# Start-up of the attention phase: order and staging buffers of the weight loads, and a modulation product split into two halves

A Trainium2 kernel in raw Bass, reviewed for correctness before it was run.

## The reference

~~~python
import numpy as np
import jax
import jax.numpy as jnp
def _softmax(x, axis=-1):
    return jax.nn.softmax(x, axis=axis)
def _gelu(x):
    return jax.nn.gelu(x, approximate=True)
def _silu(x):
    return jax.nn.silu(x)
def _sigmoid(x):
    return jax.nn.sigmoid(x)
def _layernorm(x, axis=-1, eps=1e-05):
    m = jnp.mean(x, axis=axis, keepdims=True)
    v = jnp.var(x, axis=axis, keepdims=True)
    return (x - m) / jnp.sqrt(v + eps)
def _scatter_add(tgt, idx, src, axis=0):
    return tgt.at[idx].add(src)
def _segment_sum(src, seg, n):
    return jax.ops.segment_sum(src, seg, n)
kernel_name = 'mk_adaln_d1_jaxref_r4_bb4f68'
def setup_inputs(seed: int=0):
    np.random.seed(seed)
    _w = jnp.asarray
    def _L0_attn_setup():
        import jax, jax.numpy as jnp
        import numpy as np
        B, N, D = (2, 2048, 256)
        H, Dh = (16, 64)
        P = H * Dh
        EPS = 1e-06
        DECAY_BIAS_SHIFT = 2.0
        def _elu_plus_one(x):
            return jax.nn.elu(x) + 1.0
        def _ssd_scan(q, k, v, a, eps):
            qT = jnp.moveaxis(q, 2, 0)
            kT = jnp.moveaxis(k, 2, 0)
            vT = jnp.moveaxis(v, 2, 0)
            aT = jnp.moveaxis(a, 2, 0)
            Bb, Hh, _, Dk = q.shape
            Dv = v.shape[-1]
            S0 = jnp.zeros((Bb, Hh, Dk, Dv), q.dtype)
            z0 = jnp.zeros((Bb, Hh, Dk), q.dtype)
            def step(carry, inp):
                S, z = carry
                qt, kt, vt, at = inp
                S = at[..., None, None] * S + kt[..., :, None] * vt[..., None, :]
                z = at[..., None] * z + kt
                num = jnp.einsum('bhk,bhkv->bhv', qt, S)
                den = jnp.einsum('bhk,bhk->bh', qt, z) + eps
                return ((S, z), num / den[..., None])
            _, outT = jax.lax.scan(step, (S0, z0), (qT, kT, vT, aT))
            return jnp.moveaxis(outT, 0, 2)
        key = jax.random.key(seed)
        ks = jax.random.split(key, 7)
        s_in = 1.0 / np.sqrt(D)
        s_out = 1.0 / np.sqrt(P)
        return {'x': jax.random.normal(ks[0], (B, N, D), jnp.float32), 'Wq': jax.random.normal(ks[1], (D, P), jnp.float32) * s_in, 'Wk': jax.random.normal(ks[2], (D, P), jnp.float32) * s_in, 'Wv': jax.random.normal(ks[3], (D, P), jnp.float32) * s_in, 'Wo': jax.random.normal(ks[4], (P, D), jnp.float32) * s_out, 'Wa': jax.random.normal(ks[5], (D, H), jnp.float32) * s_in, 'ba': jnp.zeros((H,), jnp.float32)}
    _L0_attn_in = _L0_attn_setup()
    def _L0_ffn_setup():
        import jax, jax.numpy as jnp
        import numpy as np
        B, S, D, E, K = (4, 512, 256, 8, 2)
        EPS, W_THRES, TEMP = (0.0001, 0.1, 1.0)
        key = jax.random.key(seed)
        k1, k2, k3, k4, k5 = jax.random.split(key, 5)
        x = jax.random.normal(k1, (B, S, D), dtype=jnp.float32)
        gate_W = jax.random.normal(k2, (D, E), dtype=jnp.float32) * 0.02
        gate_b = jnp.zeros((E,), dtype=jnp.float32)
        expert_W = jax.random.normal(k3, (E, D, D), dtype=jnp.float32) * 0.02
        expert_b = jnp.zeros((E, D), dtype=jnp.float32)
        return {'x': x, 'gate_W': gate_W, 'gate_b': gate_b, 'expert_W': expert_W, 'expert_b': expert_b}
    _L0_ffn_in = _L0_ffn_setup()
    _L0_c = _w((lambda *s: np.random.randn(*s).astype(np.float32) * 0.05)(8, 256))
    _L0_wmod = _w((lambda *s: np.random.randn(*s).astype(np.float32) * 0.05)(256, 6 * 256) * 256 ** (-0.5))
    _d = {'L0_attn_x': _L0_attn_in['x'], 'L0_attn_Wq': _L0_attn_in['Wq'], 'L0_attn_Wk': _L0_attn_in['Wk'], 'L0_attn_Wv': _L0_attn_in['Wv'], 'L0_attn_Wo': _L0_attn_in['Wo'], 'L0_attn_Wa': _L0_attn_in['Wa'], 'L0_attn_ba': _L0_attn_in['ba'], 'L0_ffn_gate_W': _L0_ffn_in['gate_W'], 'L0_ffn_gate_b': _L0_ffn_in['gate_b'], 'L0_ffn_expert_W': _L0_ffn_in['expert_W'], 'L0_ffn_expert_b': _L0_ffn_in['expert_b'], 'L0_c': _L0_c, 'L0_wmod': _L0_wmod}
    _x0 = _d['L0_attn_x']
    _d['L0_attn_x'] = jax.random.normal(jax.random.fold_in(jax.random.key(seed), 1), (8, 2048, 256), dtype=_x0.dtype)
    del _x0
    return _d
def reference(L0_attn_x, L0_attn_Wq, L0_attn_Wk, L0_attn_Wv, L0_attn_Wo, L0_attn_Wa, L0_attn_ba, L0_ffn_gate_W, L0_ffn_gate_b, L0_ffn_expert_W, L0_ffn_expert_b, L0_c, L0_wmod):
    def _L0_attn_ref(x, Wq, Wk, Wv, Wo, Wa, ba):
        import jax, jax.numpy as jnp
        import numpy as np
        B, N, D = (2, 2048, 256)
        H, Dh = (16, 64)
        P = H * Dh
        EPS = 1e-06
        DECAY_BIAS_SHIFT = 2.0
        def _elu_plus_one(x):
            return jax.nn.elu(x) + 1.0
        def _ssd_scan(q, k, v, a, eps):
            qT = jnp.moveaxis(q, 2, 0)
            kT = jnp.moveaxis(k, 2, 0)
            vT = jnp.moveaxis(v, 2, 0)
            aT = jnp.moveaxis(a, 2, 0)
            Bb, Hh, _, Dk = q.shape
            Dv = v.shape[-1]
            S0 = jnp.zeros((Bb, Hh, Dk, Dv), q.dtype)
            z0 = jnp.zeros((Bb, Hh, Dk), q.dtype)
            def step(carry, inp):
                S, z = carry
                qt, kt, vt, at = inp
                S = at[..., None, None] * S + kt[..., :, None] * vt[..., None, :]
                z = at[..., None] * z + kt
                num = jnp.einsum('bhk,bhkv->bhv', qt, S)
                den = jnp.einsum('bhk,bhk->bh', qt, z) + eps
                return ((S, z), num / den[..., None])
            _, outT = jax.lax.scan(step, (S0, z0), (qT, kT, vT, aT))
            return jnp.moveaxis(outT, 0, 2)
        b, n, _ = x.shape
        q = (x @ Wq).reshape(b, n, H, Dh).transpose(0, 2, 1, 3)
        k = (x @ Wk).reshape(b, n, H, Dh).transpose(0, 2, 1, 3)
        v = (x @ Wv).reshape(b, n, H, Dh).transpose(0, 2, 1, 3)
        q = _elu_plus_one(q)
        k = _elu_plus_one(k)
        a = jax.nn.sigmoid(x @ Wa + ba + DECAY_BIAS_SHIFT)
        a = a.transpose(0, 2, 1)
        out = _ssd_scan(q, k, v, a, EPS)
        out = out.transpose(0, 2, 1, 3).reshape(b, n, P)
        return out @ Wo
    def _L0_ffn_ref(x, gate_W, gate_b, expert_W, expert_b):
        import jax, jax.numpy as jnp
        import numpy as np
        B, S, D, E, K = (4, 512, 256, 8, 2)
        EPS, W_THRES, TEMP = (0.0001, 0.1, 1.0)
        scores = jnp.maximum((x @ gate_W + gate_b) / TEMP, EPS)
        p = jax.nn.softmax(scores, axis=-1)
        _, topk_idx = jax.lax.top_k(p, K)
        topk_mask = jax.nn.one_hot(topk_idx, E, dtype=p.dtype).sum(-2) > 0
        w = jnp.maximum(p, W_THRES)
        w_gather = jnp.take_along_axis(w, topk_idx, axis=-1)
        total = jax.lax.stop_gradient(w_gather.sum(-1, keepdims=True))
        w = w / total
        comb = jnp.where(topk_mask, w, jnp.zeros_like(w))
        y = jnp.einsum('bsd,edf->bsef', x, expert_W) + expert_b
        out = jnp.einsum('bsef,bse->bsf', y, comb) / K
        return out
    x = L0_attn_x
    mod = (_silu(L0_c) @ L0_wmod).reshape(L0_c.shape[0], 6, 1, -1)
    sa, ca, ga, sb, cb, gb = (mod[:, 0], mod[:, 1], mod[:, 2], mod[:, 3], mod[:, 4], mod[:, 5])
    ga = (2 * (ga >= 0) - 1) * jnp.maximum(jnp.abs(ga), 0.25)
    gb = (2 * (gb >= 0) - 1) * jnp.maximum(jnp.abs(gb), 0.25)
    h = _layernorm(x, axis=-1) * (1 + ca) + sa
    x = x + ga * _L0_attn_ref(h, L0_attn_Wq, L0_attn_Wk, L0_attn_Wv, L0_attn_Wo, L0_attn_Wa, L0_attn_ba)
    h = _layernorm(x, axis=-1) * (1 + cb) + sb
    x = x + gb * _L0_ffn_ref(h, L0_ffn_gate_W, L0_ffn_gate_b, L0_ffn_expert_W, L0_ffn_expert_b)
    return x
_drawn_inputs = setup_inputs
def setup_inputs(seed=0):
    import zlib
    import numpy as np
    out = dict(_drawn_inputs(seed))
    spreads = {'L0_attn_ba': (0.0, 2.0), 'L0_ffn_gate_b': (0.0, 0.453), 'L0_ffn_expert_b': (0.0, 0.8)}
    factors = {'L0_attn_Wq': 21.962, 'L0_attn_Wk': 7.636, 'L0_attn_Wa': 3.105}
    for name, (base, spread) in spreads.items():
        noise = np.random.default_rng([zlib.crc32(name.encode()), seed]).standard_normal(out[name].shape)
        drawn = base * np.exp(spread * noise) if base else spread * noise
        out[name] = jnp.asarray(drawn.astype(out[name].dtype))
    for name, factor in factors.items():
        out[name] = (out[name] * factor).astype(out[name].dtype)
    return out
~~~

## The kernel before

This version passed the check below.

Parts that the change does not touch are left out, as marked.

~~~python
import concourse.bass as bass
from concourse import mybir
from contextlib import ExitStack
F32 = mybir.dt.float32
F32R = mybir.dt.float32r
ALU = mybir.AluOpType
ACT = mybir.ActivationFunctionType
AX_X = mybir.AxisListType.X
BATCH, SEQ, D = 8, 2048, 256
HEADS, DH = 16, 64
P_DIM = HEADS * DH
EXPERTS = 8
LN_EPS = 1e-5
DEN_EPS = 1e-6
DECAY_BIAS_SHIFT = 2.0
SCORE_EPS, W_THRES = 1e-4, 0.1
TOP_K = 2
GATE_FLOOR = 0.25
CH = 128
CK = 64
SLICE = CH // 4
NCH = 4
GT = CH * NCH
NCK = GT // CK
NG = BATCH * SEQ // GT
GPB = SEQ // GT
KT = D // 128
PAIRS = HEADS // 2
PT = P_DIM // 128
VW = DH + 1
LO = 32
ROWS_B = 64
# ... lines 33 to 36 left out
def exists(T):
    return not isinstance(T, int) or 0 <= T < NG
def leads(T):
    return isinstance(T, int) and T == -1
def unit(T, u, ahead):
    Tn, p = (T, u + ahead) if u + ahead < PAIRS else (T + 1, u + ahead - PAIRS)
    return Tn, p, Tn * PAIRS + p
DENSE_JOBS = {(0, 0): ("h", 1, 0), (0, 1): ("wo", -1, 1), (1, 0): ("v", 0, 6), (1, 1): ("v", 0, 7), (2, 0): ("v", 1, 0),
# ... lines 45 to 75 left out
def adaln_block(nc, x, Wq, Wk, Wv, Wo, Wa, ba, gate_W, gate_b, expert_W, expert_b, c, wmod, out):
    tokens = x.rearrange("b (g c p) d -> (b g) p c d", p=CH, c=NCH)
    out_tokens = out.rearrange("b (g c p) d -> (b g) p c d", p=CH, c=NCH)
    x1_dram = nc.dram_tensor("x1_dram", [NG, CH, NCH, D], F32, kind="Internal").ap()
    rows_dram = nc.dram_tensor("rows_dram", [2, 2, PAIRS, 2, GT], F32, kind="Internal").ap()
    gates_dram = nc.dram_tensor("gates_dram", [2, BATCH, D], F32, kind="Internal").ap()
    with ExitStack() as keep:
        mod = keep.enter_context(nc.sbuf_tensor("mod", [128, 4, KT, BATCH], F32))
        ident = keep.enter_context(nc.sbuf_tensor("ident", [128, 128], F32))
        def psum(name, shape):
            return keep.enter_context(nc.psum_tensor(name, shape, F32))
# ... lines 87 to 90 left out
def attention_phase(nc, tokens, Wq, Wk, Wv, Wo, Wa, ba, c, wmod, x1_dram, gates_dram, rows_dram, mod, ident, bank):
    with ExitStack() as ctx:
        def sb(name, shape, dt=F32):
            return ctx.enter_context(nc.sbuf_tensor(name, shape, dt))
        def sem(name):
            return ctx.enter_context(nc.semaphore(name))
# ... lines 97 to 140 left out
        rden = sb("rden", [128, 2, NCH])
        o_sb = sb("o_sb", [128, NCH, 128])
        c_sb, c_e = h32[0:BATCH, 0, 0:D], h32[0:BATCH, 0, D:2 * D]
        gates = kd_sb[0:BATCH, :, :].rearrange("b c n -> b (c n)").rearrange("b (s d) -> b s d", s=2)
        gates_sign = o_sb[0:BATCH, :, :].rearrange("b c n -> b (c n)").rearrange("b (s d) -> b s d", s=2)
        Q, K, SCORES, EXTRA, NUM = bank[0][:, :], bank[1][:, :], *bank[2:]
        U_ODD, U_EVEN = EXTRA[:, 0, :], EXTRA[:, 1, :]
        KTR, S = SCORES[:, :, 0:GT // 2], SCORES[:, :, GT // 2:GT]
        HT = [K, SCORES[:, 1, :]]
        MODS, GATES = SCORES[:, 0, :], NUM[:, 0, :]
        KTR_S = SCORES[:, :, :].rearrange("p h (x t i) -> p h x t i", x=2, t=NCH)
        U = [(U_EVEN, U_ODD)[ch % 2][:, ch // 2 * VW:(ch // 2 + 1) * VW] for ch in range(NCK)]
        def o_bank(u):
            return SCORES[:, 0, :] if u else K
        wmod_loaded = sem("wmod_loaded"); small_loaded = sem("small_loaded"); w_loaded = [sem(f"w_loaded{i}") for i in range(5)]
        hi_split = sem("hi_split"); lo_split = sem("lo_split")
        consts_ready = sem("consts_ready"); ones_ready = sem("ones_ready"); fills = sem("fills")
        silu_e = sem("silu_e"); silu_step = sem("silu_step"); silu_ps = sem("silu_ps"); siluT_ready = sem("siluT_ready")
        mod_ps = sem("mod_ps"); mod_ready = sem("mod_ready"); gates_step = sem("gates_step")
        gates_stored = sem("gates_stored"); ga_loaded = sem("ga_loaded"); ba_ready = sem("ba_ready")
        x_loaded = sem("x_loaded"); res_loaded = sem("res_loaded"); x1_stored = sem("x1_stored")
        ln_step = sem("ln_step"); var_ready = sem("var_ready"); rstd_ready = sem("rstd_ready"); xn_ready = sem("xn_ready")
        hT_ps = sem("hT_ps"); h32_ready = sem("h32_ready"); h_hi_ready = sem("h_hi_ready"); h_lo_ready = sem("h_lo_ready")
        z_ps = sem("z_ps"); zb_ready = sem("zb_ready"); z_exp = sem("z_exp"); a_step = sem("a_step"); a_ready = sem("a_ready")
# ... lines 165 to 175 left out
        inter_ps = sem("inter_ps"); num_ps = sem("num_ps"); den_step = sem("den_step"); o_ready = sem("o_ready")
        oT_ps = sem("oT_ps"); oT32_ready = sem("oT32_ready"); oT_hi_ready = sem("oT_hi_ready"); oT_lo_ready = sem("oT_lo_ready")
        def wide(t, dims):
            return t.rearrange(f"p {dims} -> p ({dims})")
        v_flat = wide(v_sb[:, :, :, :], "c h v")
        p_flat = wide(p_sb[:, :, :, :, :], "a h t i")
        qk_flat, qs_flat, res_flat = qk_sb[:, CK:CK + 2 * GT], wide(qs_sb[:, :, :], "a n"), wide(x_res[:, :, :], "c d")
        wmod_part = [[p_flat[:, 0:3 * D], qk_flat[:, 0:3 * D]], [qs_flat[:, 0:3 * D], res_flat[:, 0:3 * D]]]
        W = KT * P_DIM
        WQ, WV, WK, WO0, WO1 = range(5)
        def kept(t, raw):
            return [(wide(t[:, i * (t.shape[1] // len(raw)):(i + 1) * (t.shape[1] // len(raw)), :], "k n"), r) for i, r in enumerate(raw)]
        big_w = [(w_hi["wq"], w_lo["wq"], [v_flat[:, 0:W]]), (w_hi["wv"], w_lo["wv"], [v_flat[:, W:2 * W]]),
                 (w_hi["wk"], w_lo["wk"], [p_flat, qk_flat]),
                 (wo_hi[:, 0:PT // 2, :], wo_lo[:, 0:PT // 2, :], [res_flat]),
                 (wo_hi[:, PT // 2:, :], wo_lo[:, PT // 2:, :], [qs_flat])]
        LOADS = [1, 8, 2, 1, 1]
        SPLIT_AT = {0: (WQ,), 1: (WV,), 3: (WK,), 4: (WO0, WO1)}
        SMALL = 3
        MOD_A = 4
        ROW_STORES = 7
        SECTION = [0, 1, 3, 4]
        def place(hd, ch):
            m = (ch - hd) % NCK
            return m % 2, m // 2
        def v_col(p, hd):
            return p // 4 * 8 + hd * 4 + p % 4
        block = ctx.enter_context(nc.Block())
        @block.sync
        def _(sp):
            wm = wmod.rearrange("(k p) n -> p k n", p=128)
            sp.dma_start(c_sb, c).then_inc(small_loaded, 16)
            sp.dma_start(ba_raw[:, :], ba.partition_broadcast(128)).then_inc(small_loaded, 16)
            sp.dma_start(wa[:, :, :], Wa.rearrange("(k p) n -> p k n", p=128)).then_inc(small_loaded, 16)
            sp.dma_start(x_in[:, :, :], tokens[0]).then_inc(x_loaded, 16)
            for half in range(2):
                for kt in range(KT):
                    sp.dma_start(wmod_part[half][kt], wm[:, kt, half * 3 * D:(half + 1) * 3 * D]).then_inc(wmod_loaded, 16)
            def load_weight(n, src):
                raws = big_w[n][2]
                rows = src.shape[0] // len(raws)
                for i, raw in enumerate(raws):
                    sp.dma_start(raw.rearrange("p (k n) -> p k n", n=src.shape[1]),
                                 src[i * rows:(i + 1) * rows].rearrange("(k p) n -> p k n", p=128)).then_inc(w_loaded[n], 16)
            load_weight(WQ, Wq)
            wv_heads = Wv.rearrange("(k p) (b q h d) -> k b h p q d", p=128, b=2, q=PAIRS // 2, h=2)
            for kt in range(KT):
                for half in range(2):
                    for hd in range(2):
                        at = kt * P_DIM + (half * 2 + hd) * (P_DIM // 4)
                        sp.dma_start(big_w[WV][2][0][:, at:at + P_DIM // 4].rearrange("p (q d) -> p q d", d=DH),
                                     wv_heads[kt, half, hd]).then_inc(w_loaded[WV], 16)
            sp.wait_ge(mod_ps, 1)
            load_weight(WK, Wk)
            load_weight(WO0, Wo[0:P_DIM // 2])
            load_weight(WO1, Wo[P_DIM // 2:])
            sp.wait_ge(gates_step, 4)
            sp.dma_start(gates_dram.rearrange("s b d -> b s d"), gates).then_inc(gates_stored, 16)
            sp.wait_ge(gates_stored, 16)
            sp.dma_start(ga[:, :, :], gates_dram[0].partition_broadcast(128)).then_inc(ga_loaded, 16)
            def store_rows(T, sT):
                dst = rows_dram[sT, 0].rearrange("q f (h t i) -> h f q t i", h=2, t=NCH)
                sp.wait_ge(a_row_ready, T + 1)
                src = [a_row[hd * PAIRS:(hd + 1) * PAIRS, :].rearrange("r (t f i) -> r t f i", f=2, i=CK) for hd in range(2)]
                sp.dma_start(dst[0, 0], src[0][:, :, 0, :]).then_inc(rows_stored, 16)
                sp.dma_start(dst[0, 1], src[0][:, :, 1, :]).then_inc(rows_stored, 16)
                sp.dma_start(dst[1, 0], src[1][:, :, 1, :]).then_inc(rows_stored, 16)
                sp.dma_start(dst[1, 1, :, 0:NCH - 1, :], src[1][:, 1:NCH, 0, :]).then_inc(rows_stored, 16)
                sp.dma_start(dst[1, 1, :, NCH - 1, :], src[1][:, 0, 0, :]).then_inc(rows_stored, 16)
# ... lines 245 to 249 left out
            def step(T, place_in_batch, u):
# ... lines 251 to 258 left out
                if u == 1 and exists(T):
                    if isinstance(T, int) and T == 0:
                        sp.wait_ge(lo_split, WO0 + 1)
                    after(sp, x1_stored, T * 16)
                    sp.dma_start(x_res[:, :, :], tokens[bass.ds(T, 1)].rearrange("g p c d -> (g p) c d"))\
# ... lines 264 to 288 left out
        def _(pool):
# ... lines 290 to 326 left out
            def add_residual(T, j):
# ... lines 328 to 330 left out
                rows = x_res[:, 2 * j:2 * j + 2, :]
                pool.tensor_tensor(rows, rows, xo[:, :, :], ALU.add).then_inc(x1_ready, 1)
            def step(T, place_in_batch, u):
                s = place_in_batch % 2
                n = T * PAIRS + u
                Ta, pa, a = unit(T, u, 3)
                na = pa % 2
                if u == 0 and exists(T - 1):
                    add_residual(T - 1, 0)
                if exists(T - 1) and (u == 1 or (u == 0 and not exists(T))):
                    add_residual(T - 1, 1)
                if exists(Ta):
                    if isinstance(Ta, int) and a == 0:
                        pool.wait_ge(lo_split, WO1 + 1)
                    pool.wait_ge(lam_loaded[na], (Ta * (PAIRS // 2) + pa // 2 + 1) * 32)
                    after(pool, inter_ps, a - 1)
                    pool.wait_ge(q_ready, a + 1)
# ... lines 348 to 352 left out
                    pool.wait_ge(oT32_ready, n + 1)
                    pool.wait_ge(oT_hi_ready, n + 1)
                    pool.tensor_tensor(oT_lo[:, u, :], oT32[:, :], oT_hi[:, u, :].bitcast(F32), ALU.subtract).then_inc(oT_lo_ready, 1)
                if u == 6 and exists(T + 2):
                    reciprocal_deviation(T + 2)
                    ln_apply(T + 2, (0, 1))
                if u == 7 and exists(T + 2):
                    ln_apply(T + 2, (2, 3))
                if leads(T) and u == 4:
                    pool.wait_ge(lo_split, WV + 1)
                    pool.memset(v_sb[:, :, :, DH:VW], 1.0).then_inc(ones_ready, 1)
            attention_steps(pool, step)
        @block.scalar
        def _(act):
            act.wait_ge(small_loaded, 16 * SMALL)
            act.activation(c_e, c_sb, ACT.Exp, scale=-1.0).then_inc(silu_e, 1)
            def split_weight(n):
                hi, _, raws = big_w[n]
                act.wait_ge(w_loaded[n], 16 * LOADS[n])
                for part, raw in kept(hi, raws):
                    ins = act.activation(part, raw, ACT.Copy)
                ins.then_inc(hi_split, 1)
            def v_out(T, half, t):
                act.wait_ge(v_ps, T * 8 + half * NCH + t + 1)
                hs = half * (HEADS // 2)
                act.activation(v_sb[:, t, hs:hs + HEADS // 2, 0:DH],
                               (Q if half == 1 and t == 3 else K)[:, :].rearrange("p (h d) -> p h d", d=DH), ACT.Copy).then_inc(v_ready, 1)
            def h_out(T, s):
                act.wait_ge(hT_ps, T * 2 + 2)
                act.wait_ge(mod_ready, 2)
                b = batch_row(T)
                for kt in range(KT):
                    act.activation(h32[:, kt, :], HT[kt][:, :], ACT.Identity, bias=mod[:, 0, kt, bass.ds(b, 1)],
                                   scale=mod[:, 1, kt, bass.ds(b, 1)]).then_inc(h32_ready, 1)
                for kt in range(KT):
                    act.wait_ge(h32_ready, T * 2 + kt + 1)
# ... lines 389 to 405 left out
            def step(T, place_in_batch, u):
                s = place_in_batch % 2
                n = T * PAIRS + u
                Ta, _, a = unit(T, u, 3)
                if exists(Ta):
                    exp_of_negative(a, K, k_sb, k_ps, k_neg, k_exp)
# ... lines 412 to 423 left out
                if not u:
                    output_copies()
                if leads(T):
                    for k in SPLIT_AT.get(u, ()):
                        split_weight(k)
                if u == 2 and exists(T + 1):
                    act.wait_ge(zb_ready, T + 2)
                    act.activation(a_tok[:, :, :], a_tok[:, :, :], ACT.Exp, scale=-1.0).then_inc(z_exp, 1)
                if exists(Ta):
                    if isinstance(Ta, int) and a == 0:
                        act.wait_ge(gates_stored, 16)
                    act.wait_ge(decay_ready, a + 1)
# ... lines 436 to 444 left out
        @block.tensor
        def _(pe):
            pe.wait_ge(consts_ready, 5)
            pe.wait_ge(silu_step, 3)
            for kt in range(KT):
                mm = pe.transpose(K[:, kt * BATCH:(kt + 1) * BATCH], c_e[:, kt * 128:(kt + 1) * 128],
                                  ident[0:BATCH, 0:BATCH])
            mm.then_inc(silu_ps, 1)
            pe.wait_ge(siluT_ready, 1)
            pe.wait_ge(wmod_loaded, 16 * 2 * KT)
            for m, sec in enumerate(SECTION):
                for kt in range(KT):
                    col = (m * KT + kt) * BATCH
                    cols = slice((sec % 3) * D + kt * 128, (sec % 3) * D + (kt + 1) * 128)
                    for k2 in range(KT):
                        pe.matmul(MODS[:, col:col + BATCH], wmod_part[sec // 3][k2][:, cols], silu_t[:, k2, :],
                                  start=(k2 == 0), stop=(k2 == KT - 1))
            for g in range(2):
                for k2 in range(KT):
                    mm = pe.matmul(GATES[0:BATCH, g * D:(g + 1) * D], silu_t[:, k2, :],
                                   wmod_part[g][k2][:, 2 * D:3 * D], start=(k2 == 0), stop=(k2 == KT - 1))
            mm.then_inc(mod_ps, 1)
            pe.wait_ge(mod_ready, 3)
            pe.wait_ge(gates_step, 3)
            def three_pass(dst, pairs):
                last = len(pairs) - 1
                for n, (s_hi, s_lo, m_hi, m_lo) in enumerate(pairs):
                    pe.matmul(dst, s_hi, m_hi, start=(n == 0), stop=False)
                    pe.matmul(dst, s_hi, m_lo, start=False, stop=False)
                    mm = pe.matmul(dst, s_lo, m_hi, start=False, stop=(n == last))
                return mm
            def project(Tn, sn, p, w, dst, done):
                h, l = h_hi[sn], h_lo[sn]
                cols = slice(p * 128, (p + 1) * 128)
                three_pass(dst[:, :], [(w_hi[w][:, kt, cols], w_lo[w][:, kt, cols], h[:, kt, 0:GT], l[:, kt, 0:GT])
                                       for kt in range(KT)]).then_inc(done, 1)
            def k_bank_free(T, u):
# ... lines 482 to 487 left out
                if u >= 3 and exists(T + 1):
                    pe.wait_ge(v_ready, T * 8 + 8 + u - 2)
            def q_bank_free(T, u):
                if u == 0 and exists(T - 1):
                    pe.wait_ge(wo_scaled, T * 2 - 1)
# ... lines 493 to 526 left out
            def v_job(T, s, half, t):
                n = T * 8 + half * NCH + t
                dst = Q if half == 1 and t == 3 else K
                if half == 1 and t == 2:
                    pe.wait_ge(oT_hi_ready, T * PAIRS + 1)
                    if exists(T + 1):
                        pe.wait_ge(h32_ready, T * 2 + 3)
                after(pe, v_ready, n - 1 if half == 1 and t == 3 else n)
                if isinstance(T, int) and T == 0 and n == 0:
                    pe.wait_ge(lo_split, WV + 1)
                pe.wait_ge(h_lo_ready, T * 2 + 2)
                for hd in range(2):
                    tok = slice(t * CH + hd * CK, (t + 1) * CH + hd * CK)
                    cols = slice((half * 2 + hd) * (P_DIM // 4), (half * 2 + hd + 1) * (P_DIM // 4))
                    mm = three_pass(dst[:, hd * D:(hd + 1) * D],
                                    [(h_hi[s][:, kt, tok], h_lo[s][:, kt, tok], w_hi["wv"][:, kt, cols],
                                      w_lo["wv"][:, kt, cols]) for kt in range(KT)])
                mm.then_inc(v_ps, 1)
            def wo_job(T, j):
                if j == 0:
                    pe.wait_ge(oT_lo_ready, T * PAIRS + PAIRS - 1)
                    if isinstance(T, int) and T == 0:
                        pe.wait_ge(lo_split, WO1 + 1)
                for pt in range(PT):
                    if j == 0 and pt == PT - 1:
                        pe.wait_ge(oT_lo_ready, T * PAIRS + PAIRS)
                    for i in range(2):
                        tok = slice((2 * j + i) * CH, (2 * j + i + 1) * CH)
                        dst = Q[:, i * D:(i + 1) * D]
                        pe.matmul(dst, oT_hi[:, pt, tok], wo_hi[:, pt, :], start=(pt == 0 and i == 0), stop=False)
# ... lines 557 to 571 left out
            def step(T, place_in_batch, u):
# ... lines 573 to 575 left out
                Tb, pb, b = unit(T, u, 2)
                Ta, pa, a = unit(T, u, 3)
                sa = s if u + 3 < PAIRS else 1 - s
                sc = s if u + 1 < PAIRS else 1 - s
                rows = [slice(i * CK, (i + 1) * CK) for i in range(2)]
                free = a if exists(Ta) or not isinstance(Ta, int) else max(0, min(a, NG * PAIRS))
                if exists(Ta):
                    pe.wait_ge(h_lo_ready, Ta * 2 + 2)
                    if isinstance(Ta, int) and a == 0:
                        pe.wait_ge(lo_split, WK + 1)
                    k_bank_free(T, u)
                    project(Ta, sa, pa, "wk", K, k_ps)
                    after(pe, q_ready, a)
                    q_bank_free(T, u)
                    project(Ta, sa, pa, "wq", Q, q_ps)
                if exists(Tc):
                    pe.wait_ge(qs_ready, c + 1)
                    pe.wait_ge(state_step, c * NCK + NCK - 1)
                    after(pe, o_ready, c)
                    pe.sem_inc(inputs_seen)
                    for ch in range(NCK):
                        state = carry[:, sc, pc, :] if ch == 0 else s_mid[:, pc % 2, ch - 1, :]
                        query = slice(ch * CK, (ch + 1) * CK)
                        for hd in range(2):
                            mm = pe.matmul(NUM[rows[ch % 2], hd, ch // 2 * VW:(ch // 2 + 1) * VW], qs_sb[rows[hd], pc % 2, query],
                                           state[rows[hd], :], start=(ch < 2), stop=False)
                    mm.then_inc(inter_ps, 1)
                if exists(Tb):
                    pe.wait_ge(kd_ready, b + 1)
                    if isinstance(Tb, int) and b == 0:
                        pe.wait_ge(ones_ready, 1)
                    pe.wait_ge(v_ready, Tb * 8 + (NCH if pb < PAIRS // 2 else 2 * NCH))
                    after(pe, state_step, b * NCK)
                    pe.sem_inc(inputs_seen)
                    for ch in range(NCK):
                        for hd in range(2):
                            half, t = place(hd, ch)
                            mm = pe.matmul(U[ch][rows[hd], :], kd_sb[rows[half], t, rows[hd]], v_sb[rows[half], t, v_col(pb, hd), :],
                                           start=True, stop=True)
                    mm.then_inc(u_ps, 1)
                if exists(Tc):
# ... lines 617 to 619 left out
                    for ch in range(NCK):
                        for hd in range(2):
                            half, t = place(hd, ch)
                            mm = pe.matmul(NUM[rows[ch % 2], hd, ch // 2 * VW:(ch // 2 + 1) * VW], p_sb[rows[half], pc % 2, hd, t, :],
                                           v_sb[rows[half], t, v_col(pc, hd), :], start=False, stop=(ch >= NCK - 2))
                    mm.then_inc(num_ps, 1)
                def transpose_o():
# ... lines 627 to 639 left out
                if u:
                    transpose_o()
                if exists(Ta):
                    pe.wait_ge(k_ready, a + 1)
                dense_job(T, s, u, 0)
                if dense_at(T, s, u, 1)[0]:
                    if exists(Ta):
                        pe.wait_ge(q_ready, a + 1)
                    else:
                        q_bank_free(T, u)
                dense_job(T, s, u, 1)
                if not u:
                    transpose_o()
                if exists(Ta):
                    pe.wait_ge(k_ready, a + 1)
                    pe.wait_ge(q_ready, a + 1)
                    after(pe, kd_ready, a)
                    after(pe, p_ready, a)
                    if u and exists(T):
                        pe.wait_ge(oT_hi_ready, n + 1)
                    if u == 0 and exists(T + 1):
                        pe.wait_ge(h32_ready, T * 2 + 4)
                    if isinstance(Ta, int) and a == 0:
                        pe.wait_ge(eye_ready, 1)
                    pe.sem_inc(inputs_seen)
                    for ch in range(NCK):
                        eye_q = qk_sb[:, 0:2 * (ch + 1) * CK].rearrange("p (x i) -> p x i", x=2)[:, :, 0:CK]
                        for hd in range(2):
                            half, t = place(hd, ch)
                            mm = pe.matmul(KTR_S[rows[half], hd, :, t, :], k_sb[rows[hd], ch * CK:(ch + 1) * CK], eye_q[rows[hd], :, :],
                                           start=True, stop=True)
                    mm.then_inc(s_ps, 1)
            attention_steps(pe, step)
        @block.vector
        def _(dve):
            dve.wait_ge(silu_e, 1)
            dve.tensor_scalar(c_e, c_e, 1.0, None, ALU.add).then_inc(silu_step, 1)
            dve.wait_ge(silu_step, 1)
            dve.reciprocal(c_e, c_e).then_inc(silu_step, 1)
            dve.wait_ge(silu_step, 2)
            dve.tensor_tensor(c_e, c_e, c_sb, ALU.mult).then_inc(silu_step, 1)
            dve.tensor_scalar(ba2[:, :].rearrange("p (h q) -> p q h", h=2), ba_raw[:, :].rearrange("p (q h) -> p q h", h=2),
                              DECAY_BIAS_SHIFT, None, ALU.add).then_inc(ba_ready, 1)
            dve.wait_ge(silu_ps, 1)
            dve.tensor_copy(silu_t[:, :, :], K[:, 0:KT * BATCH].rearrange("p (k b) -> p k b", b=BATCH))\
               .then_inc(siluT_ready, 1)
            dve.wait_ge(consts_ready, 5)
            dve.memset(a_cols[:, :, :], 0.0)
            def split_weight(n):
                hi, lo, raws = big_w[n]
                dve.wait_ge(hi_split, n + 1)
                for (low, raw), (high, _) in zip(kept(lo, raws), kept(hi, raws)):
                    ins = dve.tensor_tensor(low, raw, high.bitcast(F32), ALU.subtract)
                ins.then_inc(lo_split, 1)
            def wo_out(T, s, j):
                b = batch_row(T)
# ... lines 696 to 715 left out
            def z_out(T):
                dve.wait_ge(z_ps, T + 1)
                dve.wait_ge(ba_ready, 1)
                dve.tensor_tensor(a_tok[:, :, :], Q[:, 0:NCH * HEADS].rearrange("p (c h) -> p c h", h=HEADS),
                                  ba2[:, :].unsqueeze(1).to_broadcast([128, NCH, HEADS]), ALU.add).then_inc(zb_ready, 1)
            def sigmoid_step(T, k):
                if k == 0:
                    dve.wait_ge(z_exp, T + 1)
                    dve.tensor_scalar(a_tok[:, :, :], a_tok[:, :, :], 1.0, None, ALU.add).then_inc(a_step, 1)
                if k == 1:
                    dve.wait_ge(a_step, T * 2 + 1)
# ... lines 727 to 733 left out
            def decay_products(T):
# ... lines 735 to 737 left out
                dve.tensor_tensor_scan(lam_row[:, :], a_row[:, :], Q[ROWS_B:ROWS_B + HEADS, :], 0.0,
                                       ALU.mult, ALU.add).then_inc(lam_row_ready, 1)
            def dense_out(T, s, u, part):
                job, of, so, k = dense_at(T, s, u, part)
# ... lines 742 to 747 left out
            def chain(Tb, place_b, sb_, pb, b):
# ... lines 749 to 754 left out
                for ch in range(NCK):
# ... lines 756 to 759 left out
                    dve.scalar_tensor_tensor(dst, src, lam_bc[nb][:, (ch + 1) * CK - 1:(ch + 1) * CK], U[ch],
                                             ALU.mult, ALU.add).then_inc(state_step, 1)
            def step(T, place_in_batch, u):
                s = place_in_batch % 2
# ... lines 764 to 770 left out
                if exists(Ta):
                    dve.wait_ge(k_exp, a + 1)
                    dve.scalar_tensor_tensor(k_sb, K[:, :], 1.0, k_sb, ALU.add, ALU.max).then_inc(k_ready, 1)
                    dve.wait_ge(q_exp, a + 1)
                    dve.scalar_tensor_tensor(q_sb, Q[:, :], 1.0, q_sb, ALU.add, ALU.max).then_inc(q_ready, 1)
                if exists(Ta):
                    after(dve, p_ready, a)
                    dve.wait_ge(a_loaded[na], (Ta * (PAIRS // 2) + pa // 2 + 1) * 32)
                    dve.tensor_tensor_scan(decay[:, :, :, :].rearrange("p h t i -> p (h t i)"), a_bc[na][:, :],
                                           eye8[:, :, :].rearrange("p c i -> p (c i)"), 0.0, ALU.mult, ALU.add).then_inc(decay_ready, 1)
                if exists(Tb):
                    chain(Tb, place_b, sb_, pb, b)
                if u != 7:
                    dense_out(T, s, u, 1)
                if leads(T):
                    for k in SPLIT_AT.get(u, ()):
                        split_weight(k)
                if exists(Tc):
                    dve.wait_ge(num_ps, c + 1)
                    num = NUM[:, :, 0:NCH * VW].rearrange("p h (c v) -> p h c v", v=VW)
                    after(dve, oT_ps, c)
                    dve.tensor_scalar(den[:, :, :].unsqueeze(3), num[:, :, :, DH:VW], DEN_EPS, None, ALU.add)\
                       .then_inc(den_step, 1)
                    dve.wait_ge(den_step, 2 * c + 1)
# ... lines 795 to 800 left out
                if u == 2 and exists(T + 1):
                    sigmoid_step(T + 1, 0)
                if exists(Ta):
                    dve.wait_ge(decay_ready, a + 1)
                    dve.wait_ge(kd_ready, a + 1)
# ... lines 806 to 808 left out
                    sigmoid_step(T + 1, 1)
                    sigmoid_step(T + 1, 2)
                if 2 <= u < 2 + NCH and exists(T + 2):
                    ln_stats(T + 2, u - 2)
                    if u == 1 + NCH:
                        ln_variance(T + 2)
            for ch in range(NCH):
                ln_stats(0, ch)
            ln_variance(0)
            dve.wait_ge(mod_ps, 1)
            mods = MODS[:, 0:MOD_A * KT * BATCH].rearrange("p (m k b) -> p m k b", k=KT, b=BATCH)
            for m in range(MOD_A):
                dve.tensor_scalar(mod[:, m, :, :], mods[:, m, :, :], float(m % 2), None, ALU.add)\
                   .then_inc(mod_ready, 1)
            g_ps = GATES[0:BATCH, :].rearrange("b (s d) -> b s d", s=2)
            dve.tensor_scalar(gates_sign, g_ps, 0.0, 2.0, ALU.is_ge, ALU.mult).then_inc(gates_step, 1)
            dve.tensor_scalar(gates, g_ps, -1.0, None, ALU.mult).then_inc(gates_step, 1)
            dve.wait_ge(gates_step, 2)
            dve.scalar_tensor_tensor(gates, g_ps, GATE_FLOOR, gates, ALU.max, ALU.max).then_inc(gates_step, 1)
            dve.wait_ge(gates_step, 3)
            dve.scalar_tensor_tensor(gates, gates_sign, -1.0, gates, ALU.add, ALU.mult).then_inc(gates_step, 1)
            attention_steps(dve, step)
def expert_phase(nc, x1_dram, gates_dram, gate_W, gate_b, expert_W, expert_b, out_tokens, mod, ident, bank):
    EW = EXPERTS * D
    EB = 512 // D
    BLOCKS = 2 * EXPERTS // EB
    EB_ROWS = 2 * LO + EXPERTS
    BLOCK_ADDS = 2 * EB
    with ExitStack() as ctx:
        def sb(name, shape, dt=F32):
            return ctx.enter_context(nc.sbuf_tensor(name, shape, dt))
        def sem(name):
            return ctx.enter_context(nc.semaphore(name))
# ... lines 842 to 846 left out
        gbias = sb("gbias", [128, EXPERTS])
        gb = sb("gb", [128, BATCH, D])
        rank = sb("rank", [128, EXPERTS])
        half_neg2 = sb("half_neg2", [128, NCH])
# ... lines 851 to 868 left out
        Y = bank[0:2] + [bank[2][:, i, :] for i in range(2)]
        HT, GATE, BIAS = bank[3][:, 0, :], bank[3][:, 1, :], [bank[4][:, i, :] for i in range(2)]
# ... lines 871 to 882 left out
        ROUTE = 20
        ROUTE_BLOCK = 3
        ADDS = BLOCKS * BLOCK_ADDS
# ... lines 886 to 919 left out
        def _(pool):
# ... lines 921 to 923 left out
            for e in range(EXPERTS):
                pool.memset(rank[:, e:e + 1], float(EXPERTS - e)).then_inc(fills, 1)
            pool.wait_ge(fills, 3 + EXPERTS)
            def result(T, s, pair):
# ... lines 928 to 935 left out
                pool.wait_ge(scaled, T * 2 + pair + 1)
                pool.tensor_tensor(rows, rows, a, ALU.add).then_inc(result_ready, 1)
            def group(T, s):
                if exists(T):
# ... lines 940 to 953 left out
        def _(act):
# ... lines 955 to 962 left out
            def group(T, s):
# ... lines 964 to 977 left out
                for kt in range(KT):
                    act.wait_ge(hT_ps, Tn * 2 + kt + 1)
                    act.activation(h32[:, kt, :], HT[:, :], ACT.Identity, bias=mod[:, 2, kt, bass.ds(b, 1)],
                                   scale=mod[:, 3, kt, bass.ds(b, 1)]).then_inc(h32_ready, 1)
                    act.wait_ge(h32_ready, Tn * 2 + kt + 1)
                    act.activation(h_hi[sn][:, kt, :], h32[:, kt, :], ACT.Copy).then_inc(h_hi_ready, 1)
# ... lines 984 to 997 left out
        def _(pe):
            def y_block(T, s, j):
# ... lines 1000 to 1002 left out
                if isinstance(T, int) and T == 0 and pair == 0:
                    pe.wait_ge(lo_split, q + 1)
                for i in range(2):
                    y = Y[2 * (j % 2) + i]
# ... lines 1007 to 1065 left out
        def _(dve):
# ... lines 1067 to 1069 left out
            def split_low(q):
                dve.wait_ge(hi_split, q + 1)
                dve.tensor_tensor(piece(ew_lo, q), piece(ew_raw, q), piece(ew_hi, q).bitcast(F32), ALU.subtract)\
                   .then_inc(lo_split, 1)
            def add(T, s, m):
                j, k = m // BLOCK_ADDS, m % BLOCK_ADDS
                pair, q = j // (BLOCKS // 2), j % (BLOCKS // 2)
# ... lines 1077 to 1085 left out
                dve.scalar_tensor_tensor(a, y[:, (k // 2) * D:(k // 2 + 1) * D], comb[s % 2][:, 2 * pair + i, e:e + 1], a,
                                         ALU.mult, ALU.add).then_inc(y_added, 1)
            def ln_stats(Tn, xs, ch):
                if ch == 0:
# ... lines 1090 to 1105 left out
            def route(Tn, sn, between):
# ... lines 1107 to 1148 left out
                dve.wait_ge(comb_ready, Tn + 1)
                dve.tensor_copy(cols[0], comb[sn][:, :, :]).then_inc(comb_hi, 1)
                dve.tensor_copy(cols[2], comb[sn][:, :, :]).then_inc(comb_split, 1)
                dve.wait_ge(comb_hi, Tn + 1)
                dve.tensor_tensor(cols[1], comb[sn][:, :, :], cols[0].bitcast(F32), ALU.subtract).then_inc(comb_split, 1)
            def group(T, s):
                def adds(m0, m1):
# ... lines 1156 to 1189 left out
_INS = ["L0_attn_x", "L0_attn_Wq", "L0_attn_Wk", "L0_attn_Wv", "L0_attn_Wo", "L0_attn_Wa", "L0_attn_ba",
        "L0_ffn_gate_W", "L0_ffn_gate_b", "L0_ffn_expert_W", "L0_ffn_expert_b", "L0_c", "L0_wmod"]
_OUTS = [((BATCH, SEQ, D), "float32")]
def kernel(**inputs):
# ... lines 1194 to 1199 left out
    for name in _INS:
        a = _np.ascontiguousarray(inputs[name])
        arrays[f"in_{name}_dram"] = a
        args.append(nc.dram_tensor(f"in_{name}_dram", a.shape, _mybir.dt.from_np(a.dtype), kind="ExternalInput").ap())
    for i, (shape, dtype) in enumerate(_OUTS):
        dt = _mybir.dt.from_np(_np.dtype(dtype))
        args.append(nc.dram_tensor(f"out_{i}_dram", shape, dt, kind="ExternalOutput").ap())
# ... lines 1207 to 1211 left out
~~~

## The change

The start-up is reordered so that the first layer norm's transposes and scale-and-shift no longer wait for all of `wmod`. The modulation is computed in two halves with separate load semaphores. The first half feeds the attention's `h`, and the second runs on the tensor engine behind the first transposes. Wv and Wk are loaded and split early through the unused `v_sb`. Wq is staged in `ga` until the gates need that space, so no projection weight has to wait for a `wmod` buffer to drain.

~~~diff
--- before.py
+++ after.py
@@ -146,14 +146,14 @@
         Q, K, SCORES, EXTRA, NUM = bank[0][:, :], bank[1][:, :], *bank[2:]
         U_ODD, U_EVEN = EXTRA[:, 0, :], EXTRA[:, 1, :]
         KTR, S = SCORES[:, :, 0:GT // 2], SCORES[:, :, GT // 2:GT]
         HT = [K, SCORES[:, 1, :]]
-        MODS, GATES = SCORES[:, 0, :], NUM[:, 0, :]
+        MODS, GATES = [NUM[:, 1, :], SCORES[:, 0, :]], NUM[:, 0, :]
         KTR_S = SCORES[:, :, :].rearrange("p h (x t i) -> p h x t i", x=2, t=NCH)
         U = [(U_EVEN, U_ODD)[ch % 2][:, ch // 2 * VW:(ch // 2 + 1) * VW] for ch in range(NCK)]
         def o_bank(u):
             return SCORES[:, 0, :] if u else K
-        wmod_loaded = sem("wmod_loaded"); small_loaded = sem("small_loaded"); w_loaded = [sem(f"w_loaded{i}") for i in range(5)]
+        wmod_loaded = [sem(f"wmod_loaded{i}") for i in range(2)]; small_loaded = sem("small_loaded"); w_loaded = [sem(f"w_loaded{i}") for i in range(5)]
         hi_split = sem("hi_split"); lo_split = sem("lo_split")
         consts_ready = sem("consts_ready"); ones_ready = sem("ones_ready"); fills = sem("fills")
         silu_e = sem("silu_e"); silu_step = sem("silu_step"); silu_ps = sem("silu_ps"); siluT_ready = sem("siluT_ready")
         mod_ps = sem("mod_ps"); mod_ready = sem("mod_ready"); gates_step = sem("gates_step")
@@ -181,17 +181,18 @@
         p_flat = wide(p_sb[:, :, :, :, :], "a h t i")
         qk_flat, qs_flat, res_flat = qk_sb[:, CK:CK + 2 * GT], wide(qs_sb[:, :, :], "a n"), wide(x_res[:, :, :], "c d")
         wmod_part = [[p_flat[:, 0:3 * D], qk_flat[:, 0:3 * D]], [qs_flat[:, 0:3 * D], res_flat[:, 0:3 * D]]]
         W = KT * P_DIM
-        WQ, WV, WK, WO0, WO1 = range(5)
+        WV, WK, WQ, WO0, WO1 = range(5)
         def kept(t, raw):
             return [(wide(t[:, i * (t.shape[1] // len(raw)):(i + 1) * (t.shape[1] // len(raw)), :], "k n"), r) for i, r in enumerate(raw)]
-        big_w = [(w_hi["wq"], w_lo["wq"], [v_flat[:, 0:W]]), (w_hi["wv"], w_lo["wv"], [v_flat[:, W:2 * W]]),
-                 (w_hi["wk"], w_lo["wk"], [p_flat, qk_flat]),
+        ga_flat = wide(ga[:, :, :], "b d")
+        big_w = [(w_hi["wv"], w_lo["wv"], [v_flat[:, 0:W]]), (w_hi["wk"], w_lo["wk"], [v_flat[:, W:2 * W]]),
+                 (w_hi["wq"], w_lo["wq"], [ga_flat]),
                  (wo_hi[:, 0:PT // 2, :], wo_lo[:, 0:PT // 2, :], [res_flat]),
                  (wo_hi[:, PT // 2:, :], wo_lo[:, PT // 2:, :], [qs_flat])]
-        LOADS = [1, 8, 2, 1, 1]
-        SPLIT_AT = {0: (WQ,), 1: (WV,), 3: (WK,), 4: (WO0, WO1)}
+        LOADS = [8, 1, 1, 1, 1]
+        SPLIT_AT = {0: (WQ,), 4: (WO0, WO1)}
         SMALL = 3
         MOD_A = 4
         ROW_STORES = 7
         SECTION = [0, 1, 3, 4]
@@ -207,32 +208,35 @@
             sp.dma_start(c_sb, c).then_inc(small_loaded, 16)
             sp.dma_start(ba_raw[:, :], ba.partition_broadcast(128)).then_inc(small_loaded, 16)
             sp.dma_start(wa[:, :, :], Wa.rearrange("(k p) n -> p k n", p=128)).then_inc(small_loaded, 16)
             sp.dma_start(x_in[:, :, :], tokens[0]).then_inc(x_loaded, 16)
-            for half in range(2):
+            def load_mods(half):
                 for kt in range(KT):
-                    sp.dma_start(wmod_part[half][kt], wm[:, kt, half * 3 * D:(half + 1) * 3 * D]).then_inc(wmod_loaded, 16)
+                    sp.dma_start(wmod_part[half][kt], wm[:, kt, half * 3 * D:(half + 1) * 3 * D]).then_inc(wmod_loaded[half], 16)
+            load_mods(0)
             def load_weight(n, src):
                 raws = big_w[n][2]
                 rows = src.shape[0] // len(raws)
                 for i, raw in enumerate(raws):
                     sp.dma_start(raw.rearrange("p (k n) -> p k n", n=src.shape[1]),
                                  src[i * rows:(i + 1) * rows].rearrange("(k p) n -> p k n", p=128)).then_inc(w_loaded[n], 16)
-            load_weight(WQ, Wq)
             wv_heads = Wv.rearrange("(k p) (b q h d) -> k b h p q d", p=128, b=2, q=PAIRS // 2, h=2)
             for kt in range(KT):
                 for half in range(2):
                     for hd in range(2):
                         at = kt * P_DIM + (half * 2 + hd) * (P_DIM // 4)
                         sp.dma_start(big_w[WV][2][0][:, at:at + P_DIM // 4].rearrange("p (q d) -> p q d", d=DH),
                                      wv_heads[kt, half, hd]).then_inc(w_loaded[WV], 16)
-            sp.wait_ge(mod_ps, 1)
             load_weight(WK, Wk)
+            load_mods(1)
+            load_weight(WQ, Wq)
+            sp.wait_ge(mod_ps, 2)
             load_weight(WO0, Wo[0:P_DIM // 2])
             load_weight(WO1, Wo[P_DIM // 2:])
             sp.wait_ge(gates_step, 4)
             sp.dma_start(gates_dram.rearrange("s b d -> b s d"), gates).then_inc(gates_stored, 16)
             sp.wait_ge(gates_stored, 16)
+            sp.wait_ge(lo_split, WQ + 1)
             sp.dma_start(ga[:, :, :], gates_dram[0].partition_broadcast(128)).then_inc(ga_loaded, 16)
             def store_rows(T, sT):
                 dst = rows_dram[sT, 0].rearrange("q f (h t i) -> h f q t i", h=2, t=NCH)
                 sp.wait_ge(a_row_ready, T + 1)
@@ -358,9 +362,9 @@
                     ln_apply(T + 2, (0, 1))
                 if u == 7 and exists(T + 2):
                     ln_apply(T + 2, (2, 3))
                 if leads(T) and u == 4:
-                    pool.wait_ge(lo_split, WV + 1)
+                    pool.wait_ge(lo_split, WK + 1)
                     pool.memset(v_sb[:, :, :, DH:VW], 1.0).then_inc(ones_ready, 1)
             attention_steps(pool, step)
         @block.scalar
         def _(act):
@@ -371,8 +375,10 @@
                 act.wait_ge(w_loaded[n], 16 * LOADS[n])
                 for part, raw in kept(hi, raws):
                     ins = act.activation(part, raw, ACT.Copy)
                 ins.then_inc(hi_split, 1)
+            split_weight(WV)
+            split_weight(WK)
             def v_out(T, half, t):
                 act.wait_ge(v_ps, T * 8 + half * NCH + t + 1)
                 hs = half * (HEADS // 2)
                 act.activation(v_sb[:, t, hs:hs + HEADS // 2, 0:DH],
@@ -450,23 +456,24 @@
                 mm = pe.transpose(K[:, kt * BATCH:(kt + 1) * BATCH], c_e[:, kt * 128:(kt + 1) * 128],
                                   ident[0:BATCH, 0:BATCH])
             mm.then_inc(silu_ps, 1)
             pe.wait_ge(siluT_ready, 1)
-            pe.wait_ge(wmod_loaded, 16 * 2 * KT)
-            for m, sec in enumerate(SECTION):
-                for kt in range(KT):
-                    col = (m * KT + kt) * BATCH
-                    cols = slice((sec % 3) * D + kt * 128, (sec % 3) * D + (kt + 1) * 128)
-                    for k2 in range(KT):
-                        pe.matmul(MODS[:, col:col + BATCH], wmod_part[sec // 3][k2][:, cols], silu_t[:, k2, :],
-                                  start=(k2 == 0), stop=(k2 == KT - 1))
-            for g in range(2):
+            def modulation(half):
+                pe.wait_ge(wmod_loaded[half], 16 * KT)
+                for m, sec in enumerate(SECTION):
+                    if sec // 3 != half:
+                        continue
+                    for kt in range(KT):
+                        col = (m * KT + kt) * BATCH
+                        cols = slice((sec % 3) * D + kt * 128, (sec % 3) * D + (kt + 1) * 128)
+                        for k2 in range(KT):
+                            pe.matmul(MODS[half][:, col:col + BATCH], wmod_part[half][k2][:, cols], silu_t[:, k2, :],
+                                      start=(k2 == 0), stop=(k2 == KT - 1))
                 for k2 in range(KT):
-                    mm = pe.matmul(GATES[0:BATCH, g * D:(g + 1) * D], silu_t[:, k2, :],
-                                   wmod_part[g][k2][:, 2 * D:3 * D], start=(k2 == 0), stop=(k2 == KT - 1))
-            mm.then_inc(mod_ps, 1)
-            pe.wait_ge(mod_ready, 3)
-            pe.wait_ge(gates_step, 3)
+                    mm = pe.matmul(GATES[0:BATCH, half * D:(half + 1) * D], silu_t[:, k2, :],
+                                   wmod_part[half][k2][:, 2 * D:3 * D], start=(k2 == 0), stop=(k2 == KT - 1))
+                mm.then_inc(mod_ps, 1)
+            modulation(0)
             def three_pass(dst, pairs):
                 last = len(pairs) - 1
                 for n, (s_hi, s_lo, m_hi, m_lo) in enumerate(pairs):
                     pe.matmul(dst, s_hi, m_hi, start=(n == 0), stop=False)
@@ -532,9 +539,9 @@
                     if exists(T + 1):
                         pe.wait_ge(h32_ready, T * 2 + 3)
                 after(pe, v_ready, n - 1 if half == 1 and t == 3 else n)
                 if isinstance(T, int) and T == 0 and n == 0:
-                    pe.wait_ge(lo_split, WV + 1)
+                    pe.wait_ge(lo_split, WK + 1)
                 pe.wait_ge(h_lo_ready, T * 2 + 2)
                 for hd in range(2):
                     tok = slice(t * CH + hd * CK, (t + 1) * CH + hd * CK)
                     cols = slice((half * 2 + hd) * (P_DIM // 4), (half * 2 + hd + 1) * (P_DIM // 4))
@@ -584,8 +591,12 @@
                     if isinstance(Ta, int) and a == 0:
                         pe.wait_ge(lo_split, WK + 1)
                     k_bank_free(T, u)
                     project(Ta, sa, pa, "wk", K, k_ps)
+                    if isinstance(Ta, int) and a == 0:
+                        pe.wait_ge(lo_split, WQ + 1)
+                        q_bank_free(T, 3)
+                        q_bank_free(T, 4)
                     after(pe, q_ready, a)
                     q_bank_free(T, u)
                     project(Ta, sa, pa, "wq", Q, q_ps)
                 if exists(Tc):
@@ -649,9 +660,14 @@
                         q_bank_free(T, u)
                 dense_job(T, s, u, 1)
                 if not u:
                     transpose_o()
+                if leads(T) and u == 0:
+                    modulation(1)
                 if exists(Ta):
+                    if isinstance(Ta, int) and a == 0:
+                        pe.wait_ge(mod_ready, 4)
+                        pe.wait_ge(gates_step, 4)
                     pe.wait_ge(k_ready, a + 1)
                     pe.wait_ge(q_ready, a + 1)
                     after(pe, kd_ready, a)
                     after(pe, p_ready, a)
@@ -814,13 +830,18 @@
                         ln_variance(T + 2)
             for ch in range(NCH):
                 ln_stats(0, ch)
             ln_variance(0)
-            dve.wait_ge(mod_ps, 1)
-            mods = MODS[:, 0:MOD_A * KT * BATCH].rearrange("p (m k b) -> p m k b", k=KT, b=BATCH)
-            for m in range(MOD_A):
-                dve.tensor_scalar(mod[:, m, :, :], mods[:, m, :, :], float(m % 2), None, ALU.add)\
-                   .then_inc(mod_ready, 1)
+            def modulation(half):
+                dve.wait_ge(mod_ps, half + 1)
+                mods = MODS[half][:, 0:MOD_A * KT * BATCH].rearrange("p (m k b) -> p m k b", k=KT, b=BATCH)
+                for m in range(half * 2, half * 2 + 2):
+                    dve.tensor_scalar(mod[:, m, :, :], mods[:, m, :, :], float(m % 2), None, ALU.add)\
+                       .then_inc(mod_ready, 1)
+            modulation(0)
+            split_weight(WV)
+            split_weight(WK)
+            modulation(1)
             g_ps = GATES[0:BATCH, :].rearrange("b (s d) -> b s d", s=2)
             dve.tensor_scalar(gates_sign, g_ps, 0.0, 2.0, ALU.is_ge, ALU.mult).then_inc(gates_step, 1)
             dve.tensor_scalar(gates, g_ps, -1.0, None, ALU.mult).then_inc(gates_step, 1)
             dve.wait_ge(gates_step, 2)
~~~

## The check

The check is the build for the chip, then a run in the instruction-level simulator with its race detector on. The run must end, and the outputs must be finite and agree with the reference within bounds. The ways it can end:

A. it passes
B. a data race: two accesses to the same memory (SBUF, PSUM or DRAM) that nothing orders, a PSUM bank conflict among them
C. a semaphore race: a wait that different increments can meet, or an increment or clear that is not ordered with a wait and can change what the wait sees
D. deadlock or hang: instructions wait on each other for ever, whether the build finds the cycle, the simulator stops, or the run times out
E. NaN or inf turns up in an output or on the way
F. wrong values: finite, but they differ from the reference by more than the check allows
G. a read of memory that was never written or still holds another tile's data, or an access out of bounds
H. the build refuses the kernel: no space, an operand or instruction that the hardware rules do not allow, or a check of the builder such as low-precision accumulation
I. the chip stops the program with an error

## The review, before the run

**Most at risk: a cycle at start-up.** DVE now blocks in `modulation(1)` on `mod_ps` 2 before its first step. PE raises that only at T=-1, u=0, after the `h` job.
- At T=-1, u=0 the units `Ta`, `Tb` and `Tc` are all -1, and `("wo", -1, 1)` refers to group -2. Only the `h` transposes of group 0 run first.
- Those transposes need Pool's normalised tile, which needs `ln_variance(0)`. DVE issues that before both modulation halves.
- `modulation(0)` needs only `silu_t` and `wmod_loaded[0]`. ACT's early splits need only DMAs.
- SP issues Wv, Wk, the second `wmod` half and Wq before `sp.wait_ge(mod_ps, 2)`.
- SP's new wait for `lo_split` 3 is met by DVE at u=0, which needs nothing from SP's steps. No cycle is found.

**Counts.**
- `wmod_loaded[half]` gets 2×16 against `16 * KT` = 32.
- Wv has 8 loads and the others one each, which matches `LOADS = [8, 1, 1, 1, 1]`.
- ACT and DVE both split in the order WV, WK, WQ, WO0, WO1, so `hi_split` and `lo_split` run 1 to 5 in index order.
- `mod_ps` reaches 2, `mod_ready` 4 and `gates_step` 4. Each is raised by one engine in order.
- `h_out` waits for `mod_ready` 2, which is exactly sections m=0 and m=1.

**PSUM.**
- `MODS[0]` is `NUM[:, 1, :]`, `MODS[1]` is `SCORES[:, 0, :]` and `GATES` is `NUM[:, 0, :]`.
- The `h` transposes use K and `SCORES[:, 1, :]`. PE can therefore write them while DVE reads `MODS[0]`, and ACT can read them while PE writes `MODS[1]`, with no shared bank.
- The next writer of SCORES is the score product at T=-1, u=5, behind the new waits for `mod_ready` 4 and `gates_step` 4. NUM is next written at u=7, later in PE order.
- The Trainium skill's PSUM page says a starting matmul clears status bits over its bank and keeps the data. The half-0 gates are a closed group, so starting half 1 in that bank leaves them intact, as in the old loop over `g`.

**Staging buffers.**
- `ga_flat` holds 8×256 = 2048 floats, exactly W.
- The later gate load into `ga` waits for `lo_split` 3. That follows DVE's read of raw Wq and, through `hi_split` 3, ACT's.
- Raw Wv and Wk fill 4096 of the 4160 columns of `v_sb`. The first `v_job` and Pool's memset both wait for `lo_split` 2, which covers both.
- WO0 and WO1 overwrite `res_flat` and `qs_flat` only after `mod_ps` 2, when PE has finished the second half.
- `p_flat` and `qk_flat` now carry only the first `wmod` half. Their next writers follow PE projections or scores issued after it.

**Ordering lost with the old waits.** PE's old `lo_split` 3 came from DVE at u=3. It also ordered DVE's early reads of Q before the first Q projection. It now comes at u=0. The added `q_bank_free(T, 3)` and `q_bank_free(T, 4)` restore that order for Q jobs at u=2 and 3. They ask for events from earlier DVE and ACT steps, so they should not block for ever. For K, `k_bank_free` at u=5 asks for `v_ready` 3, the v jobs at u=2 to 4. The first K projection needs `lo_split` 2 and the first Q projection 3, and both are waited for.

**Values.** `sec // 3` sends m=0,1 to half 0 and m=2,3 to half 1. DVE reads the same columns with the same added 0 or 1. The head-permuted Wv load follows `big_w[WV]`. The arithmetic is unchanged.

**Least trusted place:** the Q bank at T=-1, u=5, because the body of `q_bank_free` is mostly not shown. Next is `silu_t`, now read later, whose declaration is also not shown. The visible aliases do not include it.

Chances: A 86%, B 5%, C 1%, D 3%, E 1%, F 2%, G 1%, H 1%, I 0%.

Forecast: A

## The result

The version passed the check. It also gave the right result on a Trainium2 chip.

## An earlier try

An earlier version of this change failed with a data race:

~~~text
PsumBankConflict: PSUM bank conflict (core 0): DVE READ(bank0) and the earlier PE WRITE(bank0) both use PSUM bank 0, partitions 64-95, and nothing orders them: the earlier instruction is PE instruction #114 and engine DVE is only synchronized with PE instructions through #90. Two engines may not access one 2048-byte PSUM bank within the same 32-partition quadrant at the same time, reads included and whether or not their bytes overlap (here partitions 0-127 on PE and 64-79 on DVE): the bank is one single-ported RAM per partition and the hardware does not arbitrate. On trn2 the NEFF runs to completion and NRT reports TRAINIUM_NC_ERROR_TYPE_PSUM_COLLISION (NRT_EXEC_COMPLETED_WITH_ERR, code 1004), a colliding read can return corrupted data and a colliding Activation or DVE write is mostly dropped; measured for every pairing of a PE write, an Activation read or write and a DVE read or write in one block, clean across quadrants and across banks. Order the two with a semaphore wait, or put them on different banks. (neuron-cc's scheduler fences such pairs, in a pass concourse does not run; Tile serializes the accesses to each PSUM bank.)
[cut]
~~~

From that version to this one:

~~~diff
--- before.py
+++ after.py
@@ -588,18 +588,20 @@
                 free = a if exists(Ta) or not isinstance(Ta, int) else max(0, min(a, NG * PAIRS))
                 if exists(Ta):
                     pe.wait_ge(h_lo_ready, Ta * 2 + 2)
                     if isinstance(Ta, int) and a == 0:
                         pe.wait_ge(lo_split, WK + 1)
                     k_bank_free(T, u)
                     project(Ta, sa, pa, "wk", K, k_ps)
                     if isinstance(Ta, int) and a == 0:
                         pe.wait_ge(lo_split, WQ + 1)
+                        q_bank_free(T, 3)
+                        q_bank_free(T, 4)
                     after(pe, q_ready, a)
                     q_bank_free(T, u)
                     project(Ta, sa, pa, "wq", Q, q_ps)
                 if exists(Tc):
                     pe.wait_ge(qs_ready, c + 1)
                     pe.wait_ge(state_step, c * NCK + NCK - 1)
                     after(pe, o_ready, c)
                     pe.sem_inc(inputs_seen)
                     for ch in range(NCK):
~~~

## Why

**Q bank, first Q projection.** This is the place where an earlier try failed.
- That try lacked only `q_bank_free(T, 3)` and `q_bank_free(T, 4)`. The tool named a DVE read of partitions 64-79 in PSUM bank 0 and an unordered earlier PE write of partitions 0-127.
- The visible DVE read that fits is the scan in `decay_products`, on `Q[ROWS_B:ROWS_B + HEADS, :]`: 64 + 16 gives rows 64-79. The write that fits, given where the two lines were put, is `project(Ta, sa, pa, "wq", Q, q_ps)` at `a == 0`. `unit(T, u, 3)` gives that at T=-1, u=5.

**Why the order had gone.** Before the change, PE waited there for `lo_split` 3. DVE raised it in its step u=3, through `3: (WK,)`, so a weight wait also held PE behind DVE's earlier reads of Q. After the change `lo_split` 3 is Wq, split at u=0, and says nothing about steps 1 to 3.

In the running loop each step's Q projection calls `q_bank_free(T, u)`. At T=-1, u<5 there is no projection, and the other visible call is made only under `if dense_at(T, s, u, 1)[0]:`. The single call at u=5 was not enough, as the earlier try shows. The two added calls supply the missing waits.

**Modulation banks.** `MODS[0]` is `NUM[:, 1, :]`. The transposes that follow use K and `SCORES[:, 1, :]`, so PE does not write the bank DVE is reading. `MODS[1]` is `SCORES[:, 0, :]`, apart from both banks ACT reads in `h_out`. The next score product waits for `mod_ready` 4 and `gates_step` 4. NUM is written later still in PE order. The old count `gates_step` 3 already named DVE's last read of GATES, since the fourth gates step reads `gates_sign` and `gates` in SBUF; `mod_ready` 4 now names the last read of MODS directly as well.

**`ga` as staging for Wq.** It holds 8×256 = 2048 floats, which is W. In DVE's order `gates_step` 4 comes before the Wq split at u=0. Without `sp.wait_ge(lo_split, WQ + 1)` the gate load could therefore overwrite raw Wq before it is read (not run).

**`v_sb` as staging.** Wv and Wk fill 2W of it. With the new numbering `lo_split` 1 means only Wv. The first `v_job` and Pool's memset therefore wait for `WK + 1` = 2.

**Counts and progress.**
- `wmod_loaded[half]` reaches 32 = `16 * KT`. Wv has 8 loads, as `LOADS` says.
- ACT and DVE split in the same order, so each count names one weight.
- DVE waits for `mod_ps` 2 after `ln_variance(0)`, `modulation(0)` and two splits. PE raises it after the first `h` transposes, which need nothing that DVE issues after that wait. SP issues the second `wmod` half and Wq before its own wait for `mod_ps` 2.

**Not settled.** No run has only one of the two added calls. Most of `q_bank_free` and the step of `decay_products` are not printed. The instruction numbers in the message were not counted out to a trip.

## On a chip

The chip run shown gave the right result, so the simulator's pass is backed for this version. A right result alone would not prove the order: the Trainium skill's page "PSUM — Partial Sum Buffer" says colliding accesses are not arbitrated and that reads near the edge of an overlap can be wrong even without an error. The claim of order rests on the race detector and the waits in the code.

## The review in hindsight

The forecast was right. The review put a start-up cycle first, under "Most at risk", but it also found the spot that mattered. The deciding step is the paragraph that begins "Ordering lost with the old waits": it noticed that `lo_split` 3 had moved from u=3 to u=0 and had been carrying the order on Q, and it tied the two added `q_bank_free` calls to that loss. The earlier try failed without exactly those calls, and the review named this as its least trusted place.

One point was left short. The review took the calls to restore the order for Q jobs at u=2 and 3 without saying why the single call at u=5 did not do so. The printed code gives a reason: at T=-1 no projection runs before u=5, and the only other visible call is conditional on a second dense job, so waits that the running loop passes step by step can be skipped in the lead-in.

## What to carry to other kernels

When a wait is moved earlier or its count is given a new meaning, list everything the old wait ordered by program order, not only the buffer it was named for. Here a weight-split count also kept a projection behind another engine's reads of its PSUM bank. Check the lead-in of a pipelined loop apart from the steady state, since guards called once per step may be skipped while a stage does not yet run. When semaphore indices are renumbered, reread every wait that uses them against the new order of increments.
